# A change to a kernel

A Trainium2 kernel in Tile for eight cores. Each change is traced through the code before it is run; then its result is given, and at the end why.

## The inputs

From the reference program:

~~~python
kernel_name = 'mk_adaln_d1_jaxref_r8_2598e1'
~~~

The reference program's inputs, by name, type and shape, before any split over the cores:

~~~text
L0_attn_x: bfloat16 [16, 256, 256]
L0_attn_w0: bfloat16 [2, 128, 128]
L0_attn_w1: bfloat16 [2, 128, 128]
L0_attn_w2: bfloat16 [2, 128, 128]
L0_attn_W_qkv: bfloat16 [256, 768]
L0_attn_W_lr: bfloat16 [256, 6]
L0_attn_b_lr: bfloat16 [6]
L0_attn_W_proj: bfloat16 [256, 256]
L0_attn_onorm_w: bfloat16 [128]
L0_ffn_gate_w: bfloat16 [64, 256]
L0_ffn_w_gate: bfloat16 [64, 176, 256]
L0_ffn_w_up: bfloat16 [64, 176, 256]
L0_ffn_w_down: bfloat16 [64, 256, 176]
L0_ffn_sh_gate: bfloat16 [352, 256]
L0_ffn_sh_up: bfloat16 [352, 256]
L0_ffn_sh_down: bfloat16 [256, 352]
L0_c: bfloat16 [16, 256]
L0_wmod: bfloat16 [256, 1536]
~~~

## The kernel

This version passes the check below. Parts that the changes do not touch are left out, as marked.

~~~python
import concourse.bass as bass
from concourse import mybir
from concourse.libnrt import PhysicalAddress, get_dma_mask_from_physical, logical_to_physical_core_id
F32 = mybir.dt.float32
BF = mybir.dt.bfloat16
I32 = mybir.dt.int32
CUT = 32
NOV = 128 - CUT
ALU = mybir.AluOpType
ACT = mybir.ActivationFunctionType
AX = mybir.AxisListType
GROUPS = [list(range(8))]
NSA, NSB, NSC = 3.4375, -4.78125, 2.03125
# ... lines 14 to 19 left out
    def tile(self, t, tag, bufs):
        h = self.slots.setdefault(tag, [])
        if len(h) >= bufs:
            self.prev[t.tensor.name] = h[-bufs]
        h.append(t.tensor.name)
# ... lines 25 to 72 left out
def kernel(tc, ins, outs):
    nc = tc.nc
    V, S, G, T, Y = nc.vector, nc.scalar, nc.gpsimd, nc.tensor, nc.sync
    out = outs[0]
    pid = nc.vector.partition_id()
    pidy = nc.sync.partition_id()
    from contextlib import ExitStack
    ctx = ExitStack()
    C = ctx.enter_context(tc.sbuf_pool(name="const", bufs=1))
    def ct(shape, dt, name):
        return C.tile(shape, dt, name=name, tag=name)
    xt = ct([128, 4, 256], BF, "xt")
    cT = ct([128, 2, 2], BF, "cT")
    EV = ctx.enter_context(tc.sbuf_pool(name="every", bufs=2))
    wmod = EV.tile([128, 2, 1536], BF, name="wmod", tag="ev", bufs=2)
    actx = ExitStack()
    W = actx.enter_context(tc.sbuf_pool(name="stage", bufs=1))
    def at(shape, dt, name, bufs=1):
# ... lines 91 to 94 left out
    wn = {w: ct([128, 2, 128], BF, f"w{w}n") for w in range(3)}
    wp = ct([128, 2, 256], BF, "wp")
    onw = ct([128, 1], BF, "onw")
    gwn = ct([64, 256], BF, "gwn")
# ... lines 99 to 101 left out
    S.dma_start(out=cT[:, :, 0], in_=ins["L0_c"][0].rearrange("(k p) -> p k", p=128), allow_slow_non_contiguous=True)
    S.dma_start(out=wmod[:, :, 0:512], in_=wmv[:, :, 0:512])
    Y.dma_start(out=xt[0:64], in_=ins["L0_attn_x"][0].rearrange("(i c) d -> c i d", c=64))
    Y.dma_start(out=cT[:, :, 1], in_=ins["L0_c"][1].rearrange("(k p) -> p k", p=128), allow_slow_non_contiguous=True)
    Y.dma_start(out=xt[64:128], in_=ins["L0_attn_x"][1].rearrange("(i c) d -> c i d", c=64))
# ... lines 107 to 109 left out
    for w in (0, 2, 1):
        Y.dma_start(out=wn[w][:], in_=ins[f"L0_attn_w{w}"][:, :, :].rearrange("h p m -> p h m"))
    def late_loads():
        Y.dma_start(out=wmod[:, :, 512:1536], in_=wmv[:, :, 512:1536])
        Y.dma_start(out=wp[:], in_=ins["L0_attn_W_proj"][:, :].rearrange("(h p) m -> p h m", p=128))
        Y.dma_start(out=onw[:], in_=ins["L0_attn_onorm_w"][:].unsqueeze(1), allow_slow_non_contiguous=True)
        Y.dma_start(out=gwn[:], in_=ins["L0_ffn_gate_w"][:, :])
        for j, src in enumerate(("L0_ffn_sh_gate", "L0_ffn_sh_up")):
            Y.dma_start(out=shn[:, j, 0:2], in_=ins[src][0:256, :].rearrange("(r p) d -> p r d", p=128))
# ... lines 119 to 124 stand in the diff
        if fn is mm or fn == T.transpose:
            return ("PE", (a[0], [a[1], a[2]]), "mm"), (fn, a), k
        name = fn.__name__
        ins = [k[q] for q in ("in_", "in0", "in1", "in_to_replace", "in_values", "scale", "scalar", "scalar1") if q in k and hasattr(k[q], "tensor")]
        out = k["out"] if "out" in k else a[0]
        if k.get("op") is ALU.pow:
            name = "pow"
        if name == "scalar_tensor_tensor":
            name = "stt"
        return (ENG[id(fn.__self__)], (out, ins), name), (fn, a), k
# ... lines 135 to 137 left out
    def run(g):
        for op in g:
            if callable(op):
                op()
            elif op is not None:
                issue(op)
    def merge(streams):
        live = [[g, pen, None, al] for g, pen, al in streams]
        while live:
            call = None
            with tc.manual_schedule(engines=set(TYP.values())):
                while live and call is None:
                    best = None
                    for st_ in list(live):
                        if st_[2] is None:
                            try:
                                st_[2] = next(st_[0])
                            except StopIteration:
                                live.remove(st_)
                                continue
                        if isinstance(st_[2], float):
                            st_[1], st_[2] = st_[2], None
                            again = True
                            continue
                        if st_[2] is None:
                            continue
                        if callable(st_[2]):
                            key = -1.0
                        else:
                            t0_, t1_ = MG.look(st_[2])
                            key = t0_ + st_[1] + (st_[3] * (t1_ - t0_) if len(st_) > 3 else 0.0)
                        if best is None or key < best[0]:
                            best = (key, st_)
                    if best is None:
                        continue
                    op, best[1][2] = best[1][2], None
                    if callable(op):
                        call = op
                    else:
                        MG.put(op)
                        issue(op)
            if call is not None:
                call()
# ... lines 181 to 184 left out
    idb = ct([128, 128], BF, "idb")
    G.memset(idb[:], 0.0)
    G.affine_select(out=idb[:], in_=idb[:], compare_op=ALU.not_equal, fill=1.0, base=0, pattern=[[-1, 128]], channel_multiplier=1)
# ... lines 188 to 194 left out
    aI = ct([128, 384], BF, "aI")
    bI = ct([128, 128], BF, "bI")
    iota = ct([128, 32], BF, "iota")
    ltab = ct([128, 8, 8], F32, "ltab")
    def consts2():
        G.memset(bdo[:], 0.0)
# ... lines 201 to 209 stand in the diff
        G.memset(mBL[:], 0.0)
        G.memset(mBL[0:64, 64:128], 1.0)
        G.tensor_tensor(out=mLE[:], in0=bdo[:], in1=mBL[:], op=ALU.add)
        G.iota(out=iota[:], pattern=[[1, 32]], base=0, channel_multiplier=0, allow_small_or_imprecise_dtypes=True)
        G.memset(ltab[:], 0.0)
        for r in range(1, 8):
            G.memset(ltab[:, r, 0:r], 1.0)
    modb = ct([128, 6, 256], F32, "modb")
    qkvT, qkn, LL, Kst = {}, {}, {}, {}
    lr = ct([128, 4, 2, 3], F32, "lr")
# ... lines 220 to 225 left out
    K = actx.enter_context(tc.sbuf_pool(name="work", bufs=1))
    def wt(shape, dt, name, bufs=1):
        t = K.tile(shape, dt, name=name, tag=name, bufs=bufs)
        MG.tile(t[:], name, bufs)
        return t
    pctx = ExitStack()
    PS = pctx.enter_context(tc.psum_pool(name="psA", bufs=1))
    def pp(shape, dt, name, tag, bufs=1):
        t = PS.tile(shape, dt, name=name, tag=tag, bufs=bufs)
        MG.tile(t[:], "ps" + tag, bufs)
        return t
    def pG(name, h):
        return pp([128, 3, 128], F32, name, f"G{h}", 2)
    def pS(shape, dt, name):
        return pp(shape, dt, name, "S")
    def pO_(shape, dt, name):
        return pp(shape, dt, name, "O")
    def pC(shape, dt, name, h=0):
# ... lines 244 to 270 stand in the diff
        for j in (2, 5):
            yield OP(V.tensor_scalar, out=sgn[:], in0=modb[:, j], scalar1=0.0, scalar2=2.0, op0=ALU.is_ge, op1=ALU.mult)
            yield OP(V.scalar_tensor_tensor, out=modb[:, j], in0=modb[:, j], scalar=-1.0, in1=modb[:, j], op0=ALU.mult, op1=ALU.max)
            yield OP(V.tensor_scalar, out=modb[:, j], in0=modb[:, j], scalar1=0.25, scalar2=None, op0=ALU.max)
            yield OP(V.scalar_tensor_tensor, out=modb[:, j], in0=sgn[:], scalar=-1.0, in1=modb[:, j], op0=ALU.add, op1=ALU.mult)
    def layernorm(src, sh, sc, out_ap, tag, lo=None, E=None):
        st = wt([128, 6], F32, "st", 2)
        yield OP(V.bn_stats, out=st[:], in_=src)
        mv = wt([128, 2], F32, "mv", 2)
        yield OP(V.bn_aggr, out=mv[:], in_=st[:])
        ve = wt([128, 1], F32, "ve", 2)
        yield OP(V.tensor_scalar, out=ve[:], in0=mv[:, 1:2], scalar1=1e-5, scalar2=None, op0=ALU.add)
        rs = wt([128, 1], F32, "rs", 2)
        yield OP(G.tensor_tensor, out=rs[:], in0=ve[:], in1=mhalf[:, 0:1], op=ALU.pow)
        z = wt([128, 256], F32, "z", 2)
        yield OP(V.tensor_scalar, out=z[:], in0=src, scalar1=mv[:, 0:1], scalar2=rs[:, 0:1], op0=ALU.subtract, op1=ALU.mult)
        if lo is None:
            yield OP(V.tensor_tensor, out=z[:], in0=z[:], in1=modb[:, sc], op=ALU.mult)
            yield OP(V.tensor_tensor, out=out_ap, in0=z[:], in1=modb[:, sh], op=ALU.add)
        else:
            yield OP(E.tensor_tensor, out=z[:], in0=z[:], in1=modb[:, sc], op=ALU.mult)
            yield OP(E.tensor_tensor, out=z[:], in0=z[:], in1=modb[:, sh], op=ALU.add)
# ... lines 293 to 306 stand in the diff
    bv = blr[:].rearrange("p (i h) -> p h i", h=2)
    for k in range(2):
        S.copy(out=wl2[:, k, :, 0:2], in_=wv[:, k, :, 0:3:2])
        S.copy(out=wl2[:, k, :, 2:3], in_=wv[:, k, :, 1:2])
# ... lines 311 to 342 stand in the diff
    def stageB(ci):
        qkvT[ci] = at([128, 6, 128], BF, "qkvT", 4)
        qkn[ci] = at([128, 6, 128], BF, "qkn", 2)
        LL[ci] = at([128, 2, 3, 128], BF, "LL", 2)
        Kst[ci] = Kbuf[ci % 2]
        sg = wt([128, 6, 128], F32, "sgq")
        qk = qkn[ci]
        for a, b in ((0, 4), (4, 6)):
            pq = pS([128, b - a, 128], F32, f"pq{a}")
# ... lines 352 to 360 stand in the diff
        yield OP(V.tensor_scalar, out=n[:], in0=n[:], scalar1=1e-5, scalar2=None, op0=ALU.add)
        yield OP(V.reciprocal, out=n[:], in_=n[:])
        yield OP(V.tensor_tensor, out=qk[:, 0:4], in0=sg[:, 0:4], in1=n[:].unsqueeze(2).to_broadcast([128, 4, 128]), op=ALU.mult)
        pt = pS([128, 6, 128], BF, "pt6")
# ... lines 365 to 370 stand in the diff
        for b in range(2):
            sl = slice(64 * b, 64 * b + 64)
            yield OP(S.copy, out=Kst[ci][sl, :, 0:2, sl], in_=pg[sl, 0:2, sl].unsqueeze(2).to_broadcast([64, 2, 2, 64]))
            yield OP(S.copy, out=Kst[ci][sl, :, 2, sl], in_=pg[sl, 2:4, sl])
    def stageB2(ci):
        for h in range(2):
            dg = wt([128, 3, 128], BF, "dg")
            yield OP(G.tensor_tensor, out=dg[:], in0=idb[:].unsqueeze(1).to_broadcast([128, 3, 128]),
                            in1=lr[:, ci, h].unsqueeze(2).to_broadcast([128, 3, 128]), op=ALU.mult)
            pll = pS([128, 3, 128], F32, "pll")
# ... lines 381 to 394 stand in the diff
        yield OP(V.tensor_tensor, out=sq[:], in0=Rt[:], in1=Rt[:], op=ALU.mult)
        pn = pC([128, 4], F32, "pn", h)
        for i in range(2):
            for b in range(2):
                yield OP(mm, pn[:, 2 * i + b:2 * i + b + 1], sq[:, b, i, :], ones[:, 0:1])
        n6 = wt([128, 6], F32, f"nn6{h}")
        yield OP(V.reduce_sum, out=n6[:, 4:6], in_=sq[:, :, 2], axis=AX.X)
# ... lines 402 to 406 left out
        yield OP(G.tensor_tensor, out=n6b[:], in0=n6[:], in1=half[:, 0:6], op=ALU.pow)
        return n6b
    w0n = ct([128, 2, 6], F32, "w0n")
    iw0n = ct([128, 2, 6], F32, "iw0n")
    def norms0(h):
# ... lines 412 to 419 stand in the diff
        if sc is None:
            yield OP(S.copy, out=dst, in_=src)
        else:
            yield OP(S.activation, out=dst, in_=src, func=ACT.Copy, scale=sc)
    def gate(h, ci, R):
        pg = pG("pg", h)
        for i in range(2):
            for b in range(2):
                yield OP(mm, pg[:, i, 64 * b:64 * b + 64], R[:, b, i], qkvT[ci][:, 2 + h, 64 * b:64 * b + 64])
        return pg
    def step(ci, h, R, sig, pg):
        vT = qkvT[ci][:, 4 + h]
        if sig is not None:
            vs = wt([128, 128], BF, f"vTs{h}")
            yield OP(V.tensor_tensor, out=vs[:].rearrange("p (b c) -> p b c", b=2), in0=vT.rearrange("p (b c) -> p b c", b=2),
                     in1=sig["s"][:, 4:6].unsqueeze(2).to_broadcast([128, 2, 64]), op=ALU.mult)
            vT = vs[:]
        for b in range(2):
            yield OP(mm, pg[:, 2, 64 * b:64 * b + 64], R[:, b, 2], vT[:, 64 * b:64 * b + 64])
        s = wt([128, 128], BF, f"s{h}")
        gh = wt([128, 2, 128], BF, f"gh{h}")
        if sig is None:
            yield OP(S.activation, out=s[:], in_=pg[:, 0], func=ACT.Sigmoid)
            yield OP(V.tensor_copy, out=gh[:], in_=pg[:, 0:2])
        else:
            for b in range(2):
                yield OP(S.activation, out=s[:, 64 * b:64 * b + 64], in_=pg[:, 0, 64 * b:64 * b + 64], func=ACT.Sigmoid, scale=sig["s"][:, b:b + 1])
            yield OP(V.tensor_tensor, out=gh[:].rearrange("p i (b c) -> p (i b) c", b=2), in0=pg[:, 0:2].rearrange("p i (b c) -> p (i b) c", b=2),
                     in1=sig["s"][:, 0:4].unsqueeze(2).to_broadcast([128, 4, 64]), op=ALU.mult)
        dhh = wt([128, 128], BF, f"dhh{h}")
        yield OP(V.tensor_tensor, out=dhh[:], in0=pg[:, 2], in1=gh[:, 1], op=ALU.mult)
        sgm = wt([128, 128], BF, f"sgm{h}")
        yield OP(V.tensor_tensor, out=sgm[:], in0=gh[:, 0], in1=s[:], op=ALU.mult)
        T3 = wt([128, 3, 128], BF, f"T3{h}")
        u = wt([128, 128], BF, f"u{h}")
        yield OP(V.scalar_tensor_tensor, out=u[:], in0=s[:], scalar=-1.0, in1=sgm[:], op0=ALU.add, op1=ALU.mult)
        yield OP(V.tensor_tensor, out=T3[:, 1], in0=pg[:, 2], in1=sgm[:], op=ALU.mult)
        yield OP(V.tensor_tensor, out=u[:], in0=s[:], in1=u[:], op=ALU.subtract)
        yield OP(V.tensor_tensor, out=T3[:, 2], in0=sgm[:], in1=gh[:, 1], op=ALU.mult)
        yield OP(V.tensor_tensor, out=T3[:, 0], in0=dhh[:], in1=u[:], op=ALU.mult)
        if sig is None:
            Ts = T3
        else:
            Ts = wt([128, 2, 128], BF, f"T3s{h}")
            yield OP(G.tensor_tensor, out=Ts[:].rearrange("p i (b c) -> p (i b) c", b=2), in0=T3[:, 0:2].rearrange("p i (b c) -> p (i b) c", b=2),
                     in1=sig["inv"][:, 0:4].unsqueeze(2).to_broadcast([128, 4, 64]), op=ALU.mult)
# ... lines 466 to 471 stand in the diff
        yield OP(V.tensor_tensor, out=pr[:], in0=Kd[:], in1=Kst[ci][:, h], op=ALU.mult)
        ptr = pC([128, 8], F32, "ptr", h)
        for j in range(3):
            yield OP(mm, ptr[:, j:j + 1], pr[:, j], ones[:, 0:1])
        tr = wt([128, 3], F32, f"tr{h}")
        yield OP(V.tensor_copy, out=tr[:], in_=ptr[:, 0:3])
# ... lines 478 to 484 left out
        yield OP(V.tensor_scalar, out=n3[:], in0=ptr[:, 4:7], scalar1=0.0, scalar2=None, op0=ALU.max)
        n3b = wt([128, 3], F32, f"n3b{h}")
        yield OP(G.tensor_tensor, out=n3b[:], in0=n3[:], in1=half[:, 0:3], op=ALU.pow)
# ... lines 488 to 490 left out
        pN = pC([128, 3, 128], BF, "pN", h)
        for j in (2, 0, 1):
            yield OP(T.transpose, pN[:, j], (T3 if j == 2 else Ts)[:, j], idb[:])
        dn = wt([128, 3, 128], BF, f"dn{h}")
        yield OP(V.tensor_scalar, out=n3b[:], in0=n3b[:], scalar1=1e-7, scalar2=None, op0=ALU.add)
        inv = wt([128, 3], F32, f"inv{h}")
        yield OP(V.reciprocal, out=inv[:], in_=n3b[:])
        i2 = wt([128, 3], F32, f"i2{h}")
        yield OP(V.tensor_tensor, out=i2[:], in0=inv[:], in1=inv[:], op=ALU.mult)
        MT = wt([128, 3, 128], BF, f"MT{h}")
        cM = wt([128, 3, 128], BF, f"cM{h}")
        yield OP(V.scalar_tensor_tensor, out=cM[:], in0=pM[:], scalar=NSC, in1=i2[:].unsqueeze(2).to_broadcast([128, 3, 128]), op0=ALU.mult, op1=ALU.mult)
        for j in range(3):
            yield OP(S.activation, out=MT[:, j], in_=pMT[:, j], func=ACT.Copy, scale=i2[:, j:j + 1])
        for j in range(3):
            yield OP(S.activation, out=dn[:, j], in_=pN[:, j], func=ACT.Copy, scale=lr[:, ci, h, j:j + 1])
        pP = pG("pP", h)
        yield OP(mm, flat(pP[:]), idb[:], aI[:, 0:384], start=True, stop=False)
        for j in range(3):
            yield OP(mm, pP[:, j], MT[:, j], bI[:], start=False, stop=False)
            yield OP(mm, pP[:, j], MT[:, j], cM[:, j], start=False, stop=True)
        Pm = wt([128, 3, 128], BF, f"Pm{h}")
        yield from cp(Pm[:], pP[:])
        if sig is not None:
            R1s = wt([128, 2, 128], BF, f"R1s{h}")
            yield OP(G.tensor_tensor, out=R1s[:], in0=R[:, :, 2], in1=sig["s"][:, 4:6].unsqueeze(2).to_broadcast([128, 2, 128]), op=ALU.mult)
            sig["sq"] = wt([128, 4], F32, f"sqs{h}", bufs=2)
            yield OP(G.tensor_tensor, out=sig["sq"][:], in0=sig["s"][:, 0:4], in1=sig["s"][:, 0:4], op=ALU.mult)
# ... lines 519 to 525 left out
        yield from cp(L1[:], pL[:])
# ... lines 527 to 530 left out
        yield from cp(NT[:], pNT[:], NSC)
# ... lines 532 to 537 left out
        yield from vfill(pW, bI[:])
# ... lines 539 to 541 left out
        yield from cp(W1[:], pW[:], 1.0 / NSC)
        pTV = pG("pTV", h)
        yield from vfill(pTV, aI[:, 0:128])
# ... lines 545 to 548 left out
        yield OP(V.tensor_tensor, out=PU[:], in0=pPU[:], in1=inv[:].unsqueeze(2).to_broadcast([128, 3, 128]), op=ALU.mult)
# ... lines 550 to 552 left out
        yield from cp(TV[:], pTV[:])
        Rn = wt([128, 2, 3, 128], BF, f"R{h}", bufs=3)
        for b in range(2):
            pX = pG("pX", h)
            yield OP(mm, flat(pX[:, 0:2]), idb[:], flat(R[:, b, 0:2]), start=True, stop=False)
            yield OP(mm, pX[:, 2], idb[:], R[:, b, 2] if sig is None else R1s[:, b], start=False, stop=False)
# ... lines 559 to 562 left out
            if b == 0:
                yield OP(S.copy, out=Rn[:, b], in_=pX[:])
# ... lines 565 to 567 left out
        if ci < 3 and ("B", ci + 1) in flags:
            pgn = yield from gate(h, ci + 1, Rn)
        n6 = yield from norms(h, Rn, None if sig is None else sig["sq"][:])
        isn = wt([128, 6], F32, f"invs{h}", bufs=2)
        yield OP(V.scalar_tensor_tensor, out=isn[:], in0=n6[:], scalar=1e-5, in1=iw0n[:, h] if sig is None else sig["iw0s"][:], op0=ALU.add, op1=ALU.mult)
        sn = wt([128, 6], F32, f"sig{h}", bufs=4)
        yield OP(V.reciprocal, out=sn[:], in_=isn[:])
        nw = {"s": sn, "inv": isn}
        states[ci, h] = (Rn, nw)
        flags.add(("X", ci, h))
        if ci < 3:
            while ("B", ci + 1) not in flags:
                yield None
            if pgn is None:
                pgn = yield from gate(h, ci + 1, Rn)
# ... lines 583 to 589 left out
    def onehot(E, q, ci):
        return OP(E.tensor_tensor, out=Sgs[q][:, ci], in0=posm[:, ci, 8 * q:8 * q + 8].unsqueeze(2).to_broadcast([128, 8, 32]),
                  in1=iota[:].unsqueeze(1).to_broadcast([128, 8, 32]), op=ALU.is_equal)
    def counts():
        pc = pS([128, 320], F32, "pc")
        for cj in range(4):
            yield OP(mm, pc[:, 0:64], ones[:], sel[:, cj], start=(cj == 0), stop=(cj == 3))
        yield OP(V.tensor_copy, out=cnt[:], in_=pc[:, 0:64])
        for cj in range(4):
            yield OP(mm, pc[0:1, 64 + 64 * cj:128 + 64 * cj], ones[:, 0:1], sel[:, cj])
        states["pc"] = pc
    def opath(ci, R, sig):
# ... lines 602 to 605 left out
        po = pO_([128, 2, 2, 128], F32, "po")
        for h in range(2):
            for i in range(2):
                for b in range(2):
                    yield OP(mm, po[:, h, i, 64 * b:64 * b + 64], R[h][:, b, i], qkvT[ci][:, h, 64 * b:64 * b + 64])
        for h in range(2):
            yield OP(V.tensor_tensor, out=gh[:, h].rearrange("p i (b c) -> p (i b) c", b=2), in0=po[:, h].rearrange("p i (b c) -> p (i b) c", b=2),
                            in1=sig[h]["s"][:, 0:4].unsqueeze(2).to_broadcast([128, 4, 64]), op=ALU.mult)
        yield OP(S.activation, out=s[:], in_=gh[:, :, 0], func=ACT.Sigmoid)
        if ci == 3:
            flags.add("s3")
        yield OP(V.tensor_tensor, out=sT[:], in0=gh[:, :, 0], in1=gh[:, :, 1], op=ALU.mult)
        yield OP(V.tensor_tensor, out=sT[:], in0=sT[:], in1=s[:], op=ALU.mult)
        pw = pO_([128, 2, 2, 128], BF, "pw1")
        for b in range(2):
            for h in range(2):
                yield OP(T.transpose, pw[:, h, b], R[h][:, b, 2], idb[:])
        w1 = wt([128, 2, 2, 128], BF, "w1nat")
        yield OP(S.copy, out=w1[:], in_=pw[:])
        po2 = pO_([128, 2, 128], F32, "po2")
# ... lines 626 to 629 left out
        for h in range(2):
            yield OP(V.tensor_tensor, out=oT[:, h].rearrange("p (b c) -> p b c", b=2), in0=po2[:, h].rearrange("p (b c) -> p b c", b=2),
                            in1=sig[h]["s"][:, 4:6].unsqueeze(2).to_broadcast([128, 2, 64]), op=ALU.mult)
        osq = wt([128, 2, 128], BF, "osq")
        yield OP(V.tensor_tensor, out=osq[:], in0=oT[:], in1=oT[:], op=ALU.mult)
        pms = pO_([128, 2], F32, "pms")
        for h in range(2):
            yield OP(mm, pms[:, h:h + 1], osq[:, h], ones[:, 0:1])
        rs = wt([128, 2], F32, "ors", 2)
        yield OP(V.tensor_scalar, out=rs[:], in0=pms[:], scalar1=1.0 / 128, scalar2=1e-5, op0=ALU.mult, op1=ALU.add)
        yield OP(G.tensor_tensor, out=rs[:], in0=rs[:], in1=mhalf[:, 0:2], op=ALU.pow)
        pa = pO_([128, 2, 256], F32, "pa")
        for h in range(2):
            yield OP(mm, pa[:, h], oT[:, h], wp[:, h, :])
        t0 = wt([128, 256], F32, "t0")
        yield OP(S.activation, out=t0[:], in_=pa[:, 0], func=ACT.Copy, scale=rs[:, 0:1])
        yield OP(V.scalar_tensor_tensor, out=t0[:], in0=pa[:, 1], scalar=rs[:, 1:2], in1=t0[:], op0=ALU.mult, op1=ALU.add)
        yield OP(E.tensor_tensor, out=t0[:], in0=t0[:], in1=modb[:, 2], op=ALU.mult)
        yield OP(E.tensor_tensor, out=x1[:, ci], in0=t0[:], in1=xt[:, ci], op=ALU.add)
        lo = wt([128, 256], BF, "h2lo")
        yield from layernorm(x1[:, ci], 3, 4, h2[:, ci], "l2", lo=lo[:], E=E)
        pt = pO_([128, 4, 128], BF, "pt4")
        for k in range(2):
            yield OP(T.transpose, pt[:, k], h2[:, ci, 128 * k:128 * k + 128], idb[:])
            yield OP(T.transpose, pt[:, 2 + k], lo[:, 128 * k:128 * k + 128], idb[:])
        yield OP(V.tensor_copy, out=h2T[:, :, 128 * ci:128 * ci + 128], in_=pt[:, 0:2])
        loT = wt([128, 2, 128], BF, "loT")
        yield OP(S.copy, out=loT[:], in_=pt[:, 2:4])
        pl = pO_([128, 64], F32, "plg")
        for k in range(2):
            yield OP(mm, pl[:], h2T[:, k, 128 * ci:128 * ci + 128], gwT[:, k, :], start=(k == 0), stop=False)
        for k in range(2):
            yield OP(mm, pl[:], loT[:, k, :], gwT[:, k, :], start=False, stop=(k == 1))
        yield OP(V.tensor_copy, out=lg[:, ci], in_=pl[:])
        yield OP(V.max, out=mx[:, ci], in_=lg[:, ci])
        if ci == 3:
            flags.add("lg3")
        m6 = wt([128, 8], F32, "m6", 2)
        yield OP(V.tensor_copy, out=m6[:, 0:6], in_=mx[:, ci, 0:6])
        yield OP(V.tensor_copy, out=m6[:, 6:7], in_=mx[:, ci, 0:1])
        yield OP(V.tensor_copy, out=m6[:, 7:8], in_=mx[:, ci, 0:1])
        rep = wt([128, 64], F32, "rep")
        yield OP(V.match_replace, out=rep[:], in_to_replace=m6[:], in_values=lg[:, ci], imm_value=-3.0e38)
        yield OP(V.tensor_tensor, out=sel[:, ci], in0=rep[:], in1=lg[:, ci], op=ALU.not_equal)
        ppo = pO_([128, 64], F32, "pp")
        yield OP(mm, ppo[:], mLT[:], sel[:, ci])
        posf = wt([128, 64], F32, "posf")
        if ci == 3:
            yield from counts()
# ... lines 679 to 688 stand in the diff
    wl = {}
    def load_pair(p):
        wgn = at([128, 2, 256], BF, "wgn", 2)
        wun = at([128, 2, 256], BF, "wun", 2)
        wgt = at([48, 2, 256], BF, "wgt", 2)
        wut = at([48, 2, 256], BF, "wut", 2)
        wdn = at([128, 2, 2, 176], BF, "wdn", 2)
        es = bass.ds(pidy * 8 + 2 * p, 2)
# ... lines 697 to 702 left out
    def prep_pair(p, pp_):
# ... lines 704 to 709 left out
        for i in range(2):
# ... lines 711 to 713 left out
            for k in range(2):
                ks = slice(128 * k, 128 * k + 128)
                b0 = 352 * k
                yield OP(T.transpose, pe[:, b0:b0 + 128], wgn[:, e, ks], idb[:])
                yield OP(T.transpose, pe[:, b0 + 128:b0 + 256], wun[:, e, ks], idb[:])
                t0, t1 = (wgt, wut) if i == 0 else (wut, wgt)
                yield OP(T.transpose, pe[:, b0 + 256:b0 + 304], t0[:, e, ks], idb[0:48, 0:48])
                yield OP(T.transpose, pe[:, b0 + 304:b0 + 352], t1[:, e, ks], idb[0:48, 0:48])
                yield OP(T.transpose, pe[:, 704 + 128 * k:832 + 128 * k], wdn[:, k, e, 0:128], idb[:])
            cpy = S.copy
# ... lines 724 to 727 left out
            for k in range(2):
                yield OP(T.transpose, pdt[64 * i:64 * i + 48, 128 * k:128 * k + 128], wdn[:, k, e, 128:176], idb[:])
            yield OP(S.copy, out=stg[64 * i:64 * i + 48, DT:DT + 256], in_=pdt[64 * i:64 * i + 48, :])
        stgs[p] = stg
    stgs = {}
    def bcast(p, pool, tag, bufs):
        every[p] = pool.tile([128, 8, SW], BF, name=f"every{p}", tag=tag, bufs=bufs)
        with tc.collective(replica_groups=GROUPS, shared_outs=[every[p][:]], sems=1) as cc:
            (recv,) = cc.sems
            inc = cc.remote_dma_broadcast_einops(every[p][:], stgs[p][:], remote_sem=recv, repeat="R p f -> S p R f")
            cc.wait_inc(recv, inc, acquire=[every[p][:]])
    def prep_shared():
        for j in range(2):
            pe = pS([128, 704], BF, "psh")
            for k in range(2):
                for r in range(3):
                    n = 128 if r < 2 else 96
                    yield OP(T.transpose, pe[:, 352 * k + 128 * r:352 * k + 128 * r + n], shn[0:n, j, r, 128 * k:128 * k + 128], idb[0:n, 0:n])
            yield OP(V.tensor_copy, out=shT[:, j].rearrange("p a b -> p (a b)"), in_=pe[:])
        pe = pS([128, 3, 256], BF, "pshd")
        for r in range(3):
            n = 128 if r < 2 else 96
            for k in range(2):
                yield OP(T.transpose, pe[0:n, r, 128 * k:128 * k + 128], shdn[:, k, 128 * r:128 * r + n], idb[:])
        yield OP(V.tensor_copy, out=shdT[:, 0:2], in_=pe[:, 0:2])
# ... lines 753 to 770 stand in the diff
        yield 0.24
        yield from prep_pair(0, pO_)
        yield lambda: (load_pair(2), bcast(0, EV, "ev", 2))
        for ci in range(4):
            while ("X", ci, 0) not in flags or ("X", ci, 1) not in flags:
                yield None
            yield 0.039
            yield from opath(ci, [states[ci, 0][0], states[ci, 1][0]], [states[ci, 0][1], states[ci, 1][1]])
            flags.add(("O", ci))
            if ci < 3:
                for q in range(2):
                    yield onehot(V, q, ci)
            yield 0.24
            if ci == 0:
                yield from prep_pair(1, pO_)
                yield lambda: (load_pair(3), bcast(1, EV, "ev", 2))
    def exps(cis):
        for ci in cis:
# ... lines 789 to 794 stand in the diff
            yield 0.1
            yield from stageB(ci)
            yield from stageB2(ci)
            flags.add(("B", ci))
        yield 0.24
        yield from prep_shared()
        yield from prep_pair(2, pS)
        while ("X", 3, 1) not in flags:
            yield None
        yield from prep_pair(3, pS)
        while ("O", 2) not in flags or "s3" not in flags:
            yield None
        yield from exps(range(3))
        while "lg3" not in flags:
            yield None
        yield from exps([3])
# ... lines 811 to 822 stand in the diff
        inc = cc.remote_dma_broadcast_einops(call[:], cnt[:], remote_sem=recv, repeat="R p f -> S p R f")
        cc.wait_inc(recv, inc, acquire=[call[:]])
    for q in range(2):
        issue(onehot(V, q, 3))
    gp = pO_([128, 4, 64], F32, "gp")
    for ci in range(4):
# ... lines 829 to 834 stand in the diff
    MP = ctx.enter_context(tc.sbuf_pool(name="moe", bufs=1, reuse_waits="tile"))
    def mt(shape, dt, name):
        return MP.tile(shape, dt, name=name, tag=name)
    def mw(shape, dt, name, bufs=2):
        return MP.tile(shape, dt, name=name, tag=name, bufs=bufs)
    bcast(2, MP, "ev2", 1)
# ... lines 841 to 844 left out
    def pB(shape, dt, name):
        return PM.tile(shape, dt, name=name, tag="B", bufs=6)
# ... lines 847 to 850 left out
    st = {}
    def softmax():
        G.tensor_tensor(out=ex[:], in0=ex[:], in1=sel[:], op=ALU.mult)
        V.reduce_sum(out=sm[:], in_=ex[:], axis=AX.X)
        V.scalar_tensor_tensor(out=sm[:], in0=Z[:], scalar=1e-20, in1=sm[:], op0=ALU.mult, op1=ALU.add)
        V.reciprocal(out=sm[:], in_=sm[:])
    def capacity():
        t8 = mt([128, 8, 64], F32, "t8")
        G.tensor_tensor(out=t8[:], in0=call[:], in1=lrow[:].unsqueeze(2).to_broadcast([128, 8, 64]), op=ALU.mult)
        V.reduce_sum(out=base[:], in_=t8[:].rearrange("p r e -> p e r"), axis=AX.X)
    def capacity2():
        G.tensor_tensor(out=gpos[:], in0=gpos[:], in1=base[:].unsqueeze(1).to_broadcast([128, 4, 64]), op=ALU.add)
        V.scalar_tensor_tensor(out=ex[:], in0=gpos[:], scalar=768.0, in1=ex[:], op0=ALU.is_lt, op1=ALU.mult)
        for ci in range(4):
# ... lines 865 to 873 left out
        S.activation(out=sl[0:n], in_=ps[0][0:n], func=ACT.Silu)
        V.tensor_tensor(out=hsT[0:n, r], in0=ps[1][0:n], in1=sl[0:n], op=ALU.mult)
    def shared_down():
        for ci in range(4):
# ... lines 878 to 881 left out
    def moeA(gp_):
        if gp_ < 2:
            Sg = Sgs[gp_]
        else:
            Sg = C.tile([128, 4, 8, 32], BF, name="Sg", tag="Sg", bufs=2)
            V.tensor_tensor(out=Sg[:], in0=posm[:, :, 8 * gp_:8 * gp_ + 8].unsqueeze(3).to_broadcast([128, 4, 8, 32]),
                            in1=iota[:].unsqueeze(1).unsqueeze(1).to_broadcast([128, 4, 8, 32]), op=ALU.is_equal)
        xg = mw([128, 2, 4, 256], BF, "xg", 2)
        for hf in range(2):
            for c2 in range(2):
# ... lines 892 to 895 left out
                (S.copy if hf == 0 or (gp_ < 2 and c2 == 1) else V.tensor_copy)(out=xg[:, hf, 2 * c2:2 * c2 + 2], in_=px[:])
        for g in (2 * gp_, 2 * gp_ + 1):
            st[g] = dict(xg=xg, Sg=Sg, o=128 * (g % 2))
    def moeT(g):
        d = st[g]
        o = 4 * (g % 2)
        Sw = mw([128, 4, 4, 32], BF, "Sw", 2)
        G.tensor_tensor(out=Sw[:], in0=d["Sg"][:, :, o:o + 4, :], in1=wq[:, :, 4 * g:4 * g + 4].unsqueeze(3).to_broadcast([128, 4, 4, 32]), op=ALU.mult)
        ST = mw([128, 4, 128], BF, "ST", 4)
        ps = pB([128, 4, 128], BF, "pst")
        for ci in range(4):
            T.transpose(ps[:, ci], Sw[:, ci].rearrange("t e s -> t (e s)"), idb[:])
        V.tensor_copy(out=ST[:], in_=ps[:])
# ... lines 909 to 912 left out
    def moeB(g):
        d = st[g]
# ... lines 915 to 923 left out
        S.activation(out=sg0[:], in_=pg0[:], func=ACT.Silu)
        hT0 = mw([128, 4, 128], BF, "hT0", 4)
        V.tensor_tensor(out=hT0[:], in0=pu0[:], in1=sg0[:], op=ALU.mult)
# ... lines 927 to 934 left out
    def downs(g, ci, o):
        d = st[g]
# ... lines 937 to 942 left out
    def combine(g, ci, Og):
        mm(yy[ci // 2][:, ci % 2], st[g]["ST"][:, ci, :], Og, start=False, stop=(g == 15))
    def moeC(g):
        Og = mw([128, 4, 256], BF, "Og", 2)
        for c2 in range(2):
# ... lines 948 to 950 left out
            (S.copy if c2 == 0 else V.tensor_copy)(out=Og[:, 2 * c2:2 * c2 + 2], in_=pO[:])
        for ci in range(4):
            combine(g, ci, Og[:, ci, :])
    with tc.manual_schedule(engines=set(TYP.values())):
# ... lines 955 to 966 left out
    def overflow():
# ... lines 968 to 971 left out
        for ci in range(4):
            mm(pcn[:, ci], ones[:, 0:1], sel[:, ci])
        S.copy(out=cnt4, in_=pcn[:])
        V.reduce_max(out=key, in_=cnt4.rearrange("o c e -> o e c"), axis=AX.X)
        V.tensor_scalar(out=nov, in0=key, scalar1=CUT + 0.5, scalar2=None, op0=ALU.is_ge)
        V.reduce_sum(out=nof, in_=nov, axis=AX.X)
        noi = mt([1, 1], I32, "noi")
        V.tensor_copy(out=noi[:], in_=nof)
        G.iota(out=io, pattern=[[1, 128]], base=0, channel_multiplier=0, allow_small_or_imprecise_dtypes=True)
        V.scalar_tensor_tensor(out=key, in0=key, scalar=64.0, in1=io[0:1, 0:64], op0=ALU.mult, op1=ALU.add)
# ... lines 982 to 985 left out
        V.tensor_copy(out=ids[:], in_=srt)
        V.tensor_scalar(out=ids[:], in0=ids[:], scalar1=63, scalar2=None, op0=ALU.bitwise_and)
        xt8 = mt([128, 2, 4, 64], F32, "t8")
        posn, wqn = xt8[:, 0], xt8[:, 1]
        for ci in range(4):
            V.tensor_scalar(out=nat_in(posn[:, ci]), in0=perm_out(posm[:, ci]), scalar1=-CUT, scalar2=None, op0=ALU.add)
            V.tensor_copy(out=nat_in(wqn[:, ci]), in_=perm_out(wq[:, ci]))
        n = nc.values_load(noi[0:1, 0:1], min_val=0, max_val=64)
        with tc.For_i(0, n, 1) as i:
            e = nc.values_load(ids[0:1, bass.ds(i, 1)], engines=[mybir.EngineType.SP, mybir.EngineType.DVE], min_val=0, max_val=63)
            one_expert(e, posn, wqn, io)
    def one_expert(e, posn, wqn, io):
# ... lines 998 to 1002 left out
        for j, src in enumerate(("L0_ffn_w_gate", "L0_ffn_w_up")):
            Y.dma_start(out=raw[:, j, 0], in_=ins[src][bass.ds(e, 1), 0:128, :].rearrange("e f d -> f (e d)"))
            Y.dma_start(out=raw[0:48, j, 1], in_=ins[src][bass.ds(e, 1), 128:176, :].rearrange("e f d -> f (e d)"))
        for h in range(2):
            Y.dma_start(out=rawd[:, h], in_=ins["L0_ffn_w_down"][bass.ds(e, 1), 128 * h:128 * h + 128, :].rearrange("e p f -> p (e f)"))
        pe = pB([128, 2, 352], BF, "xpe")
        for k in range(2):
            for j in range(2):
                T.transpose(pe[:, k, 128 * j:128 * j + 128], raw[:, j, 0, 128 * k:128 * k + 128], idb[:])
                T.transpose(pe[:, k, 256 + 48 * j:304 + 48 * j], raw[0:48, j, 1, 128 * k:128 * k + 128], idb[0:48, 0:48])
        wT = xb[:, 0:704].rearrange("p (a b) -> p a b", a=2)
        S.copy(out=wT, in_=pe[:])
        pd = pB([128, 2, 256], BF, "xpd")
        for h in range(2):
            T.transpose(pd[:, 0, 128 * h:128 * h + 128], rawd[:, h, 0:128], idb[:])
            T.transpose(pd[0:48, 1, 128 * h:128 * h + 128], rawd[:, h, 128:176], idb[:])
        wd = xa[:, 1376:1888].rearrange("p (a b) -> p a b", a=2)
        S.copy(out=wd[:, 0], in_=pd[:, 0])
        S.copy(out=wd[0:48, 1], in_=pd[0:48, 1])
        Se = mt([128, 2, 4, NOV], BF, "xSe")
        V.tensor_tensor(out=Se[:, 0], in0=posn[:, :, bass.ds(e, 1)].to_broadcast([128, 4, NOV]),
                        in1=io[:, 0:NOV].unsqueeze(1).to_broadcast([128, 4, NOV]), op=ALU.is_equal)
        V.tensor_tensor(out=Se[:, 1], in0=Se[:, 0], in1=wqn[:, :, bass.ds(e, 1)].to_broadcast([128, 4, NOV]), op=ALU.mult)
        xe = xb[:, 704:704 + 8 * NOV].rearrange("p (a b c) -> p a b c", a=2, b=4)
        for hf in range(2):
# ... lines 1028 to 1030 left out
            S.copy(out=xe[:, hf], in_=px[:])
# ... lines 1032 to 1042 left out
        for ci in range(4):
            T.transpose(pst[0:NOV, ci], Se[:, 1, ci], idb[:])
        S.copy(out=STe[0:NOV], in_=pst[0:NOV])
        for ci in range(4):
# ... lines 1047 to 1049 left out
            S.copy(out=Oe[0:NOV, ci], in_=po[0:NOV])
# ... lines 1051 to 1069 left out
        V.tensor_tensor(out=tmp[:], in0=yy[ci // 2][:, ci % 2], in1=modb[:, 5], op=ALU.mult)
        V.tensor_tensor(out=fin[:, ci], in0=tmp[:], in1=x1[:, ci], op=ALU.add)
    last = range(12, 16)
    for ci in range(4):
# ... lines 1074 to 1088 left out
    with tc.collective(replica_groups=GROUPS, shared_outs=[fall[:]], sems=4) as cc:
        for arm in tc.SwitchCoreId([TYP["Pool"], TYP["Activation"], mybir.EngineType.SP], n=128):
            rank = arm.logical % 8
            first = logical_to_physical_core_id(arm.logical - rank)
            if rank:
                pa = PhysicalAddress.from_phys(first)
                mask = get_dma_mask_from_physical(arm.pa.phys, first)
                for ci in range(4):
                    cc.remote_dma(fall[:, ci, rank - 1], fin[:, ci], remote_sem=cc.sems[ci], pid=pa.pnc, routing_id=pa.rid, dma_engine_mask=mask)
# ... lines 1098 to 1108 left out
~~~

## The check

Each version is built for the chip and then run in the instruction-level simulator with its race detector on. The run must end, and the outputs must be finite and agree with the reference within bounds. A version can fail by a data race, a semaphore race, a deadlock, NaN or inf, wrong values, a read of memory that it has not written, or a refusal by the build. The simulator fills memory that was never written with NaN and refuses most reads of bytes that still belong to an earlier tile. Tile gives a tile its slot at its first write; tiles of one tag take their slots in the order in which the code first writes them, while other ready work may be reordered; a deadlock over slots is found when the kernel is built.

## Change 1, to the kernel above

~~~diff
--- before.py
+++ after.py
@@ -119,6 +119,9 @@
             Y.dma_start(out=shn[0:96, j, 2], in_=ins[src][256:352, :])
         Y.dma_start(out=shdn[:], in_=ins["L0_ffn_sh_down"][:, :].rearrange("(h p) f -> p h f", p=128))
     MG = Merge()
+    flags = set()
+    states = {}
+    warm = ct([128, 1], F32, "warm")
     ENG = {id(V): "DVE", id(S): "Activation", id(G): "Pool", id(T): "PE"}
     TYP = {"DVE": mybir.EngineType.DVE, "Activation": mybir.EngineType.Activation, "Pool": mybir.EngineType.Pool, "PE": mybir.EngineType.PE}
     def OP(fn, *a, **k):
@@ -201,9 +204,6 @@
         G.memset(bdo[0:64, 0:64], 1.0)
         G.memset(bdo[64:128, 64:128], 1.0)
         G.tensor_copy(out=bdof[:], in_=bdo[:])
-        for j in range(3):
-            V.tensor_scalar(out=aI[:, j * 128:j * 128 + 128], in0=idb[:], scalar1=NSA, scalar2=None, op0=ALU.mult)
-        V.tensor_scalar(out=bI[:], in0=idb[:], scalar1=NSB, scalar2=None, op0=ALU.mult)
     def consts3():
         G.memset(mLT[:], 1.0)
         G.affine_select(out=mLT[:], in_=mLT[:], compare_op=ALU.is_gt, fill=0.0, base=0, pattern=[[1, 128]], channel_multiplier=-1)
@@ -244,27 +244,12 @@
         return pp(shape, dt, name, f"C{h}")
     def mm(o, l, r, start=True, stop=True):
         T.matmul(o, l, r, start=start, stop=stop, skip_group_check=True)
-    with tc.high_priority(40000):
-        cs = ct([128, 2, 2], F32, "cs")
-        S.activation(out=cs[:], in_=cT[:], func=ACT.Sigmoid)
-        cf = ct([128, 2, 2], F32, "cf")
-        V.tensor_tensor(out=cf[:], in0=cs[:], in1=cT[:], op=ALU.mult)
-        chl = [ct([128, 2, 2], BF, "chi"), ct([128, 2, 2], BF, "clo")]
-        V.tensor_copy(out=chl[0][:], in_=cf[:])
-        V.tensor_tensor(out=chl[1][:], in0=cf[:], in1=chl[0][:], op=ALU.subtract)
-        csb = K.tile([128, 2, 2, 128], BF, name="csb", tag="csb", bufs=1)
-        for q in range(2):
-            for b in range(2):
-                V.tensor_copy(out=csb[:, q, :, 64 * b:64 * b + 64], in_=chl[q][:, :, b:b + 1].to_broadcast([128, 2, 64]))
     def modmm(j):
-        pm = (pS if j == 0 else pO_)([128, 512], F32, "pm")
+        pm = pO_([128, 512], F32, "pm")
         for q in range(2):
             for k in range(2):
                 yield OP(mm, pm[:], csb[:, q, k, :], wmod[:, k, 512 * j:512 * j + 512], start=(q + k == 0), stop=(q + k == 2))
         yield OP(S.copy, out=modb[:, 2 * j:2 * j + 2, :].rearrange("p a b -> p (a b)"), in_=pm[:])
-    with tc.high_priority(40000):
-        run(modmm(0))
-        V.tensor_scalar(out=modb[:, 1], in0=modb[:, 1], scalar1=1.0, scalar2=None, op0=ALU.add)
     def modclamp():
         yield OP(V.tensor_scalar, out=modb[:, 4], in0=modb[:, 4], scalar1=1.0, scalar2=None, op0=ALU.add)
         sgn = wt([128, 256], F32, "t0")
@@ -293,14 +278,10 @@
             yield OP(S.copy, out=out_ap, in_=z[:])
             yield OP(E.tensor_tensor, out=lo, in0=z[:], in1=out_ap, op=ALU.subtract)
     R = [wt([128, 2, 3, 128], BF, f"R{h}", bufs=3) for h in range(2)]
-    pw = pS([128, 2, 128], BF, "pw")
-    for h in range(2):
-        T.transpose(pw[:, h], wn[1][:, h, :], idb[:])
     for h in range(2):
         for b in range(2):
             S.copy(out=R[h][:, b, 0], in_=wn[0][:, h])
             S.copy(out=R[h][:, b, 1], in_=wn[2][:, h])
-            V.tensor_copy(out=R[h][:, b, 2], in_=pw[:, h])
     wl2 = ct([128, 2, 2, 3], BF, "wl2")
     bl2 = ct([128, 2, 3], F32, "bl2")
     wv = wlr[:].rearrange("p k (i h) -> p k h i", h=2)
@@ -311,32 +292,75 @@
     G.tensor_scalar(out=bl2[:, :, 0:2], in0=bv[:, :, 0:3:2], scalar1=LR0, scalar2=None, op0=ALU.add)
     G.tensor_scalar(out=bl2[:, :, 2:3], in0=bv[:, :, 1:2], scalar1=LR0, scalar2=None, op0=ALU.add)
     h1T = at([128, 2, 512], BF, "h1T")
-    def stageA():
-        st = K.tile([128, 4, 6], F32, name="st4", tag="st4", bufs=1)
-        mv = K.tile([128, 4, 2], F32, name="mv4", tag="mv4", bufs=1)
+    rs = wt([128, 4], F32, "rs4")
+    mv = K.tile([128, 4, 2], F32, name="mv4", tag="mv4", bufs=1)
+    pl4 = pO_([128, 4, 6], F32, "pl")
+    def tileA(ci):
+        z = wt([128, 256], F32, "z", 2)
+        yield OP(V.scalar_tensor_tensor, out=z[:], in0=xt[:, ci], scalar=mv[:, ci, 0:1], in1=modb[:, 1], op0=ALU.subtract, op1=ALU.mult)
+        h1 = wt([128, 256], BF, "h1", 2)
+        yield OP(V.scalar_tensor_tensor, out=h1[:], in0=z[:], scalar=rs[:, ci:ci + 1], in1=modb[:, 0], op0=ALU.mult, op1=ALU.add)
+        pt = pC([128, 2, 128], BF, "pt")
+        for k in range(2):
+            yield OP(T.transpose, pt[:, k], h1[:, 128 * k:128 * k + 128], idb[:])
+        yield OP(S.copy, out=h1T[:, :, 128 * ci:128 * ci + 128], in_=pt[:])
+        for k in range(2):
+            yield OP(mm, pl4[:, ci], h1T[:, k, 128 * ci:128 * ci + 128], wl2[:, k].rearrange("p h i -> p (h i)"), start=(k == 0), stop=(k == 1))
+    st = K.tile([128, 4, 6], F32, name="st4", tag="st4", bufs=1)
+    ve = wt([128, 4], F32, "ve4")
+    with tc.high_priority(40000), tc.manual_schedule(engines=set(TYP.values())):
+        cs = ct([128, 2, 2], F32, "cs")
+        S.activation(out=cs[:], in_=cT[:], func=ACT.Sigmoid)
+        cf = ct([128, 2, 2], F32, "cf")
+        V.tensor_tensor(out=cf[:], in0=cs[:], in1=cT[:], op=ALU.mult)
+        chl = [ct([128, 2, 2], BF, "chi"), ct([128, 2, 2], BF, "clo")]
+        V.tensor_copy(out=chl[0][:], in_=cf[:])
+        V.tensor_tensor(out=chl[1][:], in0=cf[:], in1=chl[0][:], op=ALU.subtract)
+        csb = K.tile([128, 2, 2, 128], BF, name="csb", tag="csb", bufs=1)
+        for q in range(2):
+            for b in range(2):
+                V.tensor_copy(out=csb[:, q, :, 64 * b:64 * b + 64], in_=chl[q][:, :, b:b + 1].to_broadcast([128, 2, 64]))
+        pm = pS([128, 512], F32, "pm")
+        for q in range(2):
+            for k in range(2):
+                mm(pm[:], csb[:, q, k, :], wmod[:, k, 0:512], start=(q + k == 0), stop=(q + k == 2))
         for ci in range(4):
             V.bn_stats(out=st[:, ci], in_=xt[:, ci])
         for ci in range(4):
             V.bn_aggr(out=mv[:, ci], in_=st[:, ci])
-        ve = wt([128, 4], F32, "ve4")
         V.tensor_scalar(out=ve[:], in0=mv[:, :, 1], scalar1=1e-5, scalar2=None, op0=ALU.add)
-        rs = wt([128, 4], F32, "rs4")
         G.tensor_tensor(out=rs[:], in0=ve[:], in1=mhalf[:, 0:4], op=ALU.pow)
-        pl = pO_([128, 4, 6], F32, "pl")
-        for ci in range(4):
-            z = wt([128, 256], F32, "z", 2)
-            V.scalar_tensor_tensor(out=z[:], in0=xt[:, ci], scalar=mv[:, ci, 0:1], in1=modb[:, 1], op0=ALU.subtract, op1=ALU.mult)
-            h1 = wt([128, 256], BF, "h1", 2)
-            V.scalar_tensor_tensor(out=h1[:], in0=z[:], scalar=rs[:, ci:ci + 1], in1=modb[:, 0], op0=ALU.mult, op1=ALU.add)
-            pt = pC([128, 2, 128], BF, "pt")
-            for k in range(2):
-                T.transpose(pt[:, k], h1[:, 128 * k:128 * k + 128], idb[:])
-            S.copy(out=h1T[:, :, 128 * ci:128 * ci + 128], in_=pt[:])
-            for k in range(2):
-                mm(pl[:, ci], h1T[:, k, 128 * ci:128 * ci + 128], wl2[:, k].rearrange("p h i -> p (h i)"), start=(k == 0), stop=(k == 1))
-        V.tensor_tensor(out=lr[:].rearrange("p c h i -> p c (h i)"), in0=pl[:], in1=bl2[:].rearrange("p h i -> p (h i)").unsqueeze(1).to_broadcast([128, 4, 6]), op=ALU.add)
+        S.copy(out=modb[:, 0], in_=pm[:, 0:256])
+        V.tensor_scalar(out=modb[:, 1], in0=pm[:, 256:512], scalar1=1.0, scalar2=None, op0=ALU.add)
+        run(tileA(0))
+        pw = pp([128, 2, 128], BF, "pw", "G0", 2)
+        for h in range(2):
+            T.transpose(pw[:, h], wn[1][:, h, :], idb[:])
+        for h in range(2):
+            for b in range(2):
+                V.tensor_copy(out=R[h][:, b, 2], in_=pw[:, h])
+    def pro():
+        for ci in range(1, 4):
+            yield from tileA(ci)
+        yield OP(V.tensor_tensor, out=lr[:].rearrange("p c h i -> p c (h i)"), in0=pl4[:], in1=bl2[:].rearrange("p h i -> p (h i)").unsqueeze(1).to_broadcast([128, 4, 6]), op=ALU.add)
+        while "sg" not in flags:
+            yield None
         lrf = lr[:].rearrange("p a b c -> p (a b c)")
-        S.activation(out=lrf, in_=lrf, func=ACT.Softplus)
+        yield OP(S.activation, out=lrf, in_=lrf, func=ACT.Softplus)
+        flags.add("sp")
+        yield OP(S.activation, out=warm[:], in_=cs[:, 0, 0:1], func=ACT.Sigmoid)
+        for h in range(2):
+            yield from norms0(h)
+            flags.add(("N", h))
+        pgw = pO_([128, 2, 64], BF, "pgw")
+        for k in range(2):
+            yield OP(T.transpose, pgw[:, k], gwn[:, 128 * k:128 * k + 128], idb[0:64, 0:64])
+        yield OP(V.tensor_copy, out=gwT[:], in_=pgw[:])
+        for j in range(3):
+            yield OP(V.tensor_scalar, out=aI[:, j * 128:j * 128 + 128], in0=idb[:], scalar1=NSA, scalar2=None, op0=ALU.mult)
+        yield OP(V.tensor_scalar, out=bI[:], in0=idb[:], scalar1=NSB, scalar2=None, op0=ALU.mult)
+        yield OP(V.tensor_scalar, out=wp[:], in0=wp[:], scalar1=onw[:, 0:1], scalar2=None, op0=ALU.mult)
+        flags.add("pl")
     Kbuf = [at([128, 2, 3, 128], BF, f"Kst{q}") for q in range(2)]
     for q in range(2):
         V.memset(Kbuf[q][:], 0.0)
@@ -352,9 +376,11 @@
             for k in range(2):
                 yield OP(mm, pq[:].rearrange("p a b -> p (a b)"), h1T[:, k, 128 * ci:128 * ci + 128], wqkv[:, k, 128 * a:128 * b], start=(k == 0), stop=(k == 1))
             yield OP(S.activation, out=sg[:, a:b], in_=pq[:], func=ACT.Sigmoid)
+            if ci == 0 and a:
+                flags.add("sg")
             yield OP(V.tensor_tensor, out=sg[:, 0:4] if a == 0 else qk[:, 4:6], in0=pq[:], in1=sg[:, a:b], op=ALU.mult)
         sq = wt([128, 4, 128], F32, "sqq")
-        yield OP(G.tensor_tensor, out=sq[:], in0=sg[:, 0:4], in1=sg[:, 0:4], op=ALU.mult)
+        yield OP((V if ci == 0 else G).tensor_tensor, out=sq[:], in0=sg[:, 0:4], in1=sg[:, 0:4], op=ALU.mult)
         n = wt([128, 4], F32, "qn", 2)
         yield OP(V.reduce_sum, out=n[:], in_=sq[:], axis=AX.X)
         yield OP(G.tensor_tensor, out=n[:], in0=n[:], in1=half[:, 0:4], op=ALU.pow)
@@ -365,6 +391,7 @@
         for j in range(6):
             yield OP(T.transpose, pt[:, j], qk[:, j], idb[:])
         yield OP(S.copy, out=qkvT[ci][:], in_=pt[:])
+        flags.add(("Q", ci))
         pg = pS([128, 4, 128], F32, "pgs")
         for j in range(4):
             yield OP(mm, pg[:, j], qkvT[ci][:, 2 + j], qkvT[ci][:, 2 + j])
@@ -381,14 +408,8 @@
             yield OP(mm, pll[:].rearrange("p a b -> p (a b)"), bdo[:], dg[:].rearrange("p a b -> p (a b)"))
             for j in range(3):
                 yield OP(S.activation, out=LL[ci][:, h, j], in_=pll[:, j], func=ACT.Copy, scale=lr[:, ci, h, j:j + 1])
-    with tc.high_priority(30000):
-        stageA()
-        run(stageB(0))
     consts2()
-    with tc.high_priority(25000):
-        run(stageB2(0))
     late_loads()
-    V.tensor_scalar(out=wp[:], in0=wp[:], scalar1=onw[:, 0:1], scalar2=None, op0=ALU.mult)
     consts3()
     def norms(h, Rt, scl):
         sq = wt([128, 2, 3, 128], BF, f"sqn{h}")
@@ -412,8 +433,6 @@
         n6 = yield from norms(h, R[h], None)
         yield OP(V.tensor_scalar, out=w0n[:, h], in0=n6[:], scalar1=1e-30, scalar2=None, op0=ALU.max)
         yield OP(V.reciprocal, out=iw0n[:, h], in_=w0n[:, h])
-    for h in range(2):
-        run(norms0(h))
     def flat(ap):
         return ap.rearrange("p a b -> p (a b)")
     def cp(dst, src, sc=None):
@@ -466,6 +485,8 @@
         pGr = pG("pGr", h)
         for j in (1, 2, 0):
             yield OP(mm, pGr[:, j], T3[:, j], T3[:, j])
+        while ("B", ci) not in flags or ("N", h) not in flags:
+            yield None
         Kd = wt([128, 3, 128], BF, f"Kd{h}")
         yield OP(V.tensor_tensor, out=Kd[:], in0=pGr[:], in1=LL[ci][:, h], op=ALU.mult)
         pr = wt([128, 3, 128], BF, f"pr{h}")
@@ -679,10 +700,6 @@
         yield OP(V.scalar_tensor_tensor, out=posf[:], in0=ppo[:], scalar=1.0, in1=sel[:, ci], op0=ALU.add, op1=ALU.mult)
         yield OP(V.tensor_scalar, out=perm_out(posm[:, ci]), in0=nat_in(posf[:]), scalar1=-1.0, scalar2=None, op0=ALU.add)
     gwT = ct([128, 2, 64], BF, "gwT")
-    pgw = pO_([128, 2, 64], BF, "pgw")
-    for k in range(2):
-        T.transpose(pgw[:, k], gwn[:, 128 * k:128 * k + 128], idb[0:64, 0:64])
-    V.tensor_copy(out=gwT[:], in_=pgw[:])
     every = {}
     shT = ct([128, 2, 2, 352], BF, "shT")
     shdT = ct([128, 3, 256], BF, "shdT")
@@ -753,18 +770,18 @@
         yield OP(V.tensor_copy, out=shdT[0:96, 2], in_=pe[0:96, 2])
     load_pair(0)
     load_pair(1)
-    flags = set()
-    states = {}
-    lrow = ct([128, 8], F32, "lrow")
-    V.tensor_copy(out=lrow[:], in_=ltab[:].rearrange("p a b -> p (a b)")[:, bass.ds(pid * 8, 8)])
     def chain(h):
         R_, sig = R[h], None
+        while ("Q", 0) not in flags:
+            yield None
         pg = yield from gate(h, 0, R_)
         for ci in range(4):
             while ci == 3 and ("O", 0) not in flags:
                 yield None
             R_, sig, pg = yield from step(ci, h, R_, sig, pg)
     def outs_():
+        while "pl" not in flags:
+            yield None
         yield from modmm(1)
         yield from modmm(2)
         yield from modclamp()
@@ -789,6 +806,12 @@
             yield OP(G.tensor_scalar, out=nmx[:, ci:ci + 1], in0=mx[:, ci, 0:1], scalar1=-1.0, scalar2=None, op0=ALU.mult)
             yield OP(S.activation, out=ex[:, ci], in_=lg[:, ci], func=ACT.Exp, bias=nmx[:, ci:ci + 1], accum_out=Z[:, ci:ci + 1])
     def feed():
+        yield 0.0
+        yield from stageB(0)
+        while "sp" not in flags:
+            yield None
+        yield from stageB2(0)
+        flags.add(("B", 0))
         for ci in range(1, 4):
             while ci > 1 and (("X", ci - 2, 0) not in flags or ("X", ci - 2, 1) not in flags):
                 yield None
@@ -811,12 +834,11 @@
         yield OP(S.activation, out=warm[:], in_=Z[:, 3:4], func=ACT.Silu)
     nmx, Z, sm = (ct([128, 4], F32, n) for n in ("nmx", "Z", "sm"))
     ex, gpos = (ct([128, 4, 64], F32, n) for n in ("ex", "gpos"))
-    warm = ct([128, 1], F32, "warm")
     cnt = ct([128, 64], F32, "cnt")
     cmi = ct([1, 1], I32, "cmi")
     Sgs = [C.tile([128, 4, 8, 32], BF, name=f"Sg{q}", tag="Sg", bufs=2) for q in range(2)]
     with tc.high_priority(20000):
-        merge([(chain(0), 0.0, 0.082), (chain(1), 0.0, 0.082), (outs_(), 0.3, -0.046), (feed(), 0.35, -0.089)])
+        merge([(pro(), 0.2, 0.0), (chain(0), 0.0, 0.082), (chain(1), 0.0, 0.082), (outs_(), 0.3, -0.046), (feed(), 0.35, -0.089)])
     call = ct([128, 8, 64], F32, "call")
     with tc.collective(replica_groups=GROUPS, shared_outs=[call[:]], sems=1) as cc:
         (recv,) = cc.sems
@@ -829,6 +851,8 @@
         for cj in range(4):
             mm(gp[:, ci], (mLT if cj == ci else mLE if cj < ci else mBL)[:], sel[:, cj], start=(cj == 0), stop=(cj == 3))
     V.tensor_copy(out=gpos[:], in_=gp[:])
+    lrow = ct([128, 8], F32, "lrow")
+    V.tensor_copy(out=lrow[:], in_=ltab[:].rearrange("p a b -> p (a b)")[:, bass.ds(pid * 8, 8)])
     V.reduce_max(out=cmi[:], in_=states["pc"][0:1, 64:320], axis=AX.X)
     pctx.close()
     actx.close()
~~~

### Trace

Step 1. Hunks in order.
- `flags`, `states` and `warm` move up beside `MG`.
- The `aI` and `bI` fills leave consts2.
- The csb preparation and `run(modmm(0))` leave; modmm always uses tag O.
- `pw` leaves tag S.
- stageA becomes the per-tile generator `tileA`, a manual block at priority 40000, and the stream `pro`. `pl4` is on tag O, `pt` on C0, `pw` on G0.
- stageB sets "sg" and ("Q", ci), and for ci 0 its square runs on V.
- The direct runs of stageA, stageB(0), stageB2(0) and norms0, and the wp scaling, go.
- step waits for ("B", ci) and ("N", h); chain waits for ("Q", 0); outs_ waits for "pl".
- The gwT transposes move into pro; feed gains chunk 0; merge gets a fifth stream.
- `lrow` moves after the merge.

Step 2. Names. `tileA` reads `rs`, `mv`, `pl4`, `modb`, `wl2`, `h1T` and `xt`, all bound before the manual block. The kernel later rebinds `st = {}`, but bn_stats uses `st` directly, before that, and no new generator captures it. layernorm and opath have their own `rs`, `mv`, `ve`, `pw`. `pro` names `norms0` and `gwT`, bound after its definition but before `merge` pulls the first item. `csb` is bound before modmm(1) runs. `cs` stays live for `in_=cs[:, 0, 0:1]`. Rebinding in a left-out line is not visible.

Step 3. Manual block. V makes cs·cT, chi/clo and csb; four matmuls put [128,512] F32, 2048 bytes, one bank, into pm. `S.copy(out=modb[:, 0], in_=pm[:, 0:256])` and `V.tensor_scalar(out=modb[:, 1], in0=pm[:, 256:512], ...)` read one bank from two engines. The PSUM page of the Trainium skill counts two readers in one bank and quadrant as a collision. Both name the one tile pm, however, and Tile serializes two engines on one bank within a tensor, so the pair is ordered. Operands: V has one PSUM input; G.pow reads ve and mhalf from SBUF; the modb columns do not overlap. The old result was modb[:,1] = copy + 1, the new one adds 1 straight from PSUM: the same value.

Step 4. `tileA(0)`: z reads mv[:,0], modb[:,1]; h1 reads rs[:,0], modb[:,0]; all are issued earlier. pt goes to C0, S copies it to h1T[:, :, 0:128], and pl4[:,0] gets two matmuls with start at k=0. A start clears bits over the bank, but group ci closes at k=1 before ci+1 opens, because the block issues group 0 and pro then yields the others in sequence; data stays. Trips 1 and 3 write pl4[:,1] and pl4[:,3]. Then lr is read from all four columns. Complete.

Step 5. PSUM slots. Tag O, one slot: pl4, pgw, then modmm(1)'s pm. Could outs_ write tag O between pl4 and pgw? `while "pl" not in flags` holds it until after pgw's copy. Tag S: pm in the block, then feed's pq0, pq4, pt6, pgs, pll, pll, in one stream; counts' pS tile comes much later, as in the old order. Tag C0: pt four times, pn of norms0(0), then chain 0's ptr. Chain reaches ptr only past `("N", h) not in flags`, so pn is already consumed. C1 begins with norms0(1)'s pn in the same way. G0, two slots: pw, pg, pGr, next; pw's readers are V copies already issued in the manual block, and pg is last read by the T3 operations before pGr's successor. No slot cycle appears.

Step 6. Stream cycle? pro's `while "sg" not in flags` needs feed's second sigmoid in stageB(0); that needs only h1T chunk 0 and wqkv. feed's `while "sp" not in flags` needs pro's softplus, which follows. chain(h) needs "Q",0 from feed, then "B",0 from feed and "N",h from pro. outs_ needs "pl" from pro. feed's wait on X in the chunk loop is for ci > 1 only, and its wait on ("X", 3, 1) comes after that loop. pro waits on nothing but "sg". The graph has no cycle. Each flag is set on resumption, after the preceding op was issued.

Step 7. Chunk data. stageB2(0) reads lr after "sp", hence after softplus; bdo comes from consts2, issued before the merge. LL and Kst of chunk 0 are read in Kd/pr after ("B",0). gate(h,0) reads qkvT[0] after ("Q",0), and R[h] columns 0, 1 (S copies); step reads column 2 (V, block). stageB(1) reads h1T[128:256]; feed gets there after "sp", when pro has issued tileA(1..3). Kbuf memsets are before the merge. norms0's shared tags sqn{h}, nn6{h} are reached by chain only after N.

Step 8. aI and bI. Formerly written before everything; now in pro after both norms0 and pgw. chain's first reads are `mm, flat(pP[:]), idb[:], aI[:, 0:384]` and `MT[:, j], bI[:]`. Does a flag guard them? step waits for ("N", h), and N0 is set before norms0(1), pgw and the four fills; "pl" is not awaited by chain. So the code alone does not order aI before chain 0's pP; merge's key order does. If pP were issued first it would read unwritten bytes.

Step 9. Estimate that race in the issue order. From softplus, feed does two serial dg (G, 384 columns), pll, six scaled copies through single slots: some 4 us to ("B",0). Meanwhile pro does norms0(0), norms0(1), about 3 us each, partly beside it, then pgw and four small V operations; about 7 us. Chain 0 after B still has Kd, pr, three ptr matmuls, tr, left-out operations, n3, the G pow, inv, i2, cM, then six S activations before pP: 4 to 5 us more, so about 9 us. V gaps in that latency-bound chain let pro's ready fills in, although pro carries 0.2 against 0.0. The margin favours aI first, but Merge's cost model is left out, so this stays open as a possibility, not a finding.

Step 10. wp and gwT. late_loads is issued before the merge, so the wp and gwn DMAs precede pro's reads in program order, and Tile adds the waits. opath reads wp and gwT in outs_, after "pl". wp is scaled in place once; a [P,1] BF onw scalar is a legal V operand. iw0n is used after N. V stalling for the load blocks no DMA on the Y queue.

Step 11. stageB's square on V for ci 0 has two inputs from the same SBUF tile, partition 0. `lrow` now reads ltab after consts3 and before capacity's use; actx and pctx closings do not touch pool const. `warm` is written by S twice and is never read in the printed lines. Space: no tile grows, and the same tags appear with the same sizes.

Step 12. Weighing. Slots, flags and operand rules close by printed lines. The riskiest new access is pP's read of aI/bI; no flag closes it, only the issue order from `key = t0_ + st_[1]`, which by step 9's estimate puts the fills first. If it fails, the likely form is a read of memory never written. The forecast is a pass, with that doubt.

Verdict before the run: it passes the check (chance of passing: 75 in 100).

### Result

The version read memory that it had not written, or went out of bounds.

~~~text
concourse.bass_interp.WorkerFailure: Worker process crashed during simulation: 1 (exit code 1), 2 (exit code 1), 3 (exit code 1), 4 (exit code 1), 5 (exit code 1), 6 (exit code 1), 7 (exit code 1), 8 (exit code 1)
Worker 1 raised RuntimeError: Attempt to read data for sbuf tensor aI_149 (id: 30) accessed memory that's uninitialized
(The other workers' errors are in this exception's `raised`, and on stderr.)
~~~

## Trying a fix

Step 8 found this fault: aI_149 in the message is `aI`, which `pP` reads through `aI[:, 0:384]` in `step` while only "pl" follows its fills. Moving the `aI` and `bI` fills ahead of `norms0` puts them under the ("N", h) wait that `step` already makes.

~~~diff
--- before.py
+++ after.py
@@ -350,4 +350,7 @@
         flags.add("sp")
         yield OP(S.activation, out=warm[:], in_=cs[:, 0, 0:1], func=ACT.Sigmoid)
+        for j in range(3):
+            yield OP(V.tensor_scalar, out=aI[:, j * 128:j * 128 + 128], in0=idb[:], scalar1=NSA, scalar2=None, op0=ALU.mult)
+        yield OP(V.tensor_scalar, out=bI[:], in0=idb[:], scalar1=NSB, scalar2=None, op0=ALU.mult)
         for h in range(2):
             yield from norms0(h)
@@ -357,7 +360,4 @@
             yield OP(T.transpose, pgw[:, k], gwn[:, 128 * k:128 * k + 128], idb[0:64, 0:64])
         yield OP(V.tensor_copy, out=gwT[:], in_=pgw[:])
-        for j in range(3):
-            yield OP(V.tensor_scalar, out=aI[:, j * 128:j * 128 + 128], in0=idb[:], scalar1=NSA, scalar2=None, op0=ALU.mult)
-        yield OP(V.tensor_scalar, out=bI[:], in0=idb[:], scalar1=NSB, scalar2=None, op0=ALU.mult)
         yield OP(V.tensor_scalar, out=wp[:], in0=wp[:], scalar1=onw[:, 0:1], scalar2=None, op0=ALU.mult)
         flags.add("pl")
~~~

The stream `pro` issues all four fills before it can set ("N", 0) or ("N", 1), and every printed read of `aI` and `bI` in `step` comes after that wait. The fills read only `idb`, written before the merge, so no wait cycle, tile or slot is added. The remaining doubt is a second fault hidden by the crash, perhaps in a left-out line or in the changed merge order. A pass is likely. Chance of passing: 86 in 100.

The patched version passed the check.

The pass confirms that `aI` is now written before any chain reads it, and that no second fault had been hidden; the patched version was not run on a chip. The patch cures the fault by putting the four fills ahead of `flags.add(("N", h))`. It keeps them in `pro` and delays `norms0` and both flags behind them. Filling in the manual block before the merge would serve too. The two hunks are one move.

## Why change 1 failed

Tile orders a read after a write only when the write comes first in program order, and `merge` settles that order for ops of different streams. A fill traced after its reader becomes a later write after a read. Before the change the fills stood in `consts2()`, called before the merge, so every chain found them written. A chip would be harmed as well: by the code, TensorE multiplies whatever bytes lie in `aI`, with nothing holding it for the fill (not run).

The trace in hindsight. Step 9 went wrong. Step 8 had the defect: "the code alone does not order aI before chain 0's pP". Step 9 then overruled it with guessed times ("about 7 us", "about 9 us", "The margin favours aI first") that no printed line supports, and step 12 called a pass. Step 8's own next claim, "merge's key order does", was false too: the run read `aI` before it was written, so the keys did not put the fills first. Its "Formerly written before everything" is also too strong: `consts2()` was called after `run(stageB(0))`, though before the merge.

The printed code gave reason not to rely on keys: each stream offers one op at a time, and `pro` starts with `0.2` against `0.0` for the chains. Of the flags that `pro` sets, only "pl" follows the fills, and `chain` never tests it; its wait for `("O", 0)`, which lies behind "pl", comes only at `ci == 3`. The patched version leaves the keys alone and passes with the fills placed ahead of a flag that `step` does await.

Step 6's "pro waits on nothing but "sg"" holds, but it shows freedom from a cycle, not that the data is written. Step 5's claim that `pgw` is consumed before `modmm(1)` is sound through "pl".

Step 3 is right that Tile orders the two readers of `pm`.

To carry over. When constant fills move from straight-line code into one of several merged streams, find for each reader in another stream a flag that is set after the fill and that the reader's stream awaits before the read, directly or through other flags, or keep the fill ahead of the merge; an estimate of issue times is no guard.
